# A change to a kernel

A Trainium2 kernel in raw Bass. Each change is traced through the code before it is run; then its result is given, and at the end why.

## The inputs

From the reference program:

~~~python
kernel_name = 'mk_conv_preact_d2_conv_nchw256_r2_3f93f1'
~~~

The reference program's inputs, by name, type and shape:

~~~text
x: float32 [2, 128, 32, 32]
L0_conv_Wq: float32 [8, 16, 16]
L0_conv_bq: float32 [8, 16]
L0_conv_Wk: float32 [8, 16, 16]
L0_conv_bk: float32 [8, 16]
L0_conv_Wv: float32 [8, 16, 16]
L0_conv_bv: float32 [8, 16]
L0_conv_Wp: float32 [8, 16, 16]
L0_conv_bp: float32 [8, 16]
L1_conv_conv_w: float32 [128, 1, 7, 7]
L1_conv_conv_b: float32 [128]
L1_conv_ln_g: float32 [128]
L1_conv_ln_b: float32 [128]
L1_conv_w1: float32 [128, 512]
L1_conv_b1: float32 [512]
L1_conv_w2: float32 [512, 128]
L1_conv_b2: float32 [128]
~~~

## The kernel

This version passes the check below. Parts that the changes do not touch are left out, as marked.

~~~python
from contextlib import ExitStack
import concourse.bass as bass
from concourse import mybir
F32 = mybir.dt.float32
BF16 = mybir.dt.bfloat16
F32R = mybir.dt.float32r
ACT = mybir.ActivationFunctionType
ALU = mybir.AluOpType
AX = mybir.AxisListType
P = 128
B = 2
HEADS, D = 8, 16
SIDE = 32
N = SIDE * SIDE
T = B * HEADS
NT = N // P
HALF = N // 2
PARTS = 2
TERMS = 3
# ... lines 20 to 26 stand in the diff
VW = 32
PR = 4
KS = 7
PAD = KS // 2
WIDE = SIDE + 2 * PAD
PADDED = WIDE * WIDE
SHIFTS = 4
CG = P // SHIFTS
# ... lines 35 to 40 left out
DVE_TAPS = (14, 12)
# ... lines 42 to 44 left out
POOL_TAPS = tuple(KS * KS - PE_TAPS[b] - DVE_TAPS[b] for b in range(B))
PIECES = ((0, 0, N), (1, 0, HALF), (1, HALF, N))
OUTPUTS = PIECES[:-1] + ((1, HALF, HALF + N // 4), (1, HALF + N // 4, N))
TOP = SIDE // 2 + PAD
GN_EPS = 1e-5
# ... lines 50 to 52 left out
C_SOON = V_B1 + FC
(C_WV, C_WP, C_ID, C_CENTRE, C_MEAN, C_ONES, C_MASK) = range(C_SOON, C_SOON + 7 * P, P)
C_TAPS = C_MASK + CG
C_CONV = C_TAPS + TAPS
C_END = C_CONV + KS * KS
# ... lines 58 to 84 stand in the diff
        def sem(name):
            return ctx.enter_context(nc.semaphore(name))
        xs = sb("xs", [P, B, N])
        xn = sb("xn", [P, B, N])
        w = sb("w", [P, C_END])
        bv = sb("bv", [P, 1])
        bout = sb("bout", [P, 1])
        hl = sb("hl", [P, B, 2, PARTS, N], F32R)
        qs = sb("qs", [P, CELLS * N], F32R)
        ks = sb("ks", [P, CELLS * N], F32R)
        minus = sb("minus", [PARTS, N])
        yc2 = sb("yc2", [P, B, N])
        diag = sb("diag", [P, N])
        va = sb("va", [P, T * NT * VW])
        pr = sb("pr", [P, PR, N])
        mx = sb("mx", [P, 2, NT])
        mparts = sb("mparts", [P, 2, PARTS * NT], F32R)
        mrows = sb("mrows", [PARTS * NT, 2, P], F32R)
        u = sb("u", [P, 2, 2 * P])
        rden = sb("rden", [P, 2, 4, 2])
        ot = sb("ot", [P, NT, T * D])
        oc = sb("oc", [P, B, N])
        x1 = xs
# ... lines 108 to 110 left out
        gn_tiles = [[sb(f"gn{k}_{n}", [P, m]) for n, m in (("stats", 12), ("chan", 2), ("dev", 1), ("spread", 1),
                                                           ("vareps", 1), ("rstd", 1), ("mean", 1))]
                    for k in range(2 * B)]
        variance = sb("variance", [P, len(PIECES), N // 4])
# ... lines 115 to 118 left out
        loaded = sb("loaded", [P, 1])
        warm = sb("warm", [P, HALF], BF16)
        b1s = sb("b1s", [P, FC])
        w1s = sb("w1s", [P, HID])
        w1g = sb("w1g", [P, HID])
# ... lines 124 to 134 stand in the diff
        acc_pool = spare[:, 2 * N:3 * N]
        product = spare[:, 3 * N:4 * N]
        products = [product, acc[1]]
        y = [xn[:, b, :] for b in range(B)]
        yc = [yc2[:, b, :] for b in range(B)]
        sq = y
        yn = yc2
        hid = [halves[0].rearrange("p (f n) -> p f n", f=FC), pr]
        fin = [oc[:, b, :] for b in range(B)]
        lower = ps[:, 4:6, :].rearrange("p a n -> p (a n)")
        upper = ps[:, 6:8, :].rearrange("p a n -> p (a n)")
        projected = [sm, [lower, upper]]
        conv_out = sm[0]
        centred = sm[1]
        mlp_out = lower
        def var_out(k):
            return sm[0][:, 0:quarter(k)] if k == 0 else pv[:, P * k:P * k + quarter(k)]
        def scale_out(k):
            return sm[1] if k == 0 else mi
        def quarter(k):
            return (PIECES[k][2] - PIECES[k][1]) // 4
        def tiles(k):
# ... lines 157 to 162 stand in the diff
        ones = w[:, C_ONES:C_ONES + P]
        def vec(c, n=1):
            return w[:, c:c + n]
        def image(tile):
            return tile.rearrange("p (a c) -> p a c", c=SIDE)
        def window(k, tap):
            _, lo, hi = PIECES[k]
# ... lines 170 to 175 left out
        def S(name, b=None):
            full = name if b is None else f"{name}_{b}"
            if full not in made:
                made[full] = sem(full)
            return made[full]
        s_ready = sem("s_ready")
        max_done = sem("max_done")
        m_step = sem("m_step")
        mt_ready = sem("mt_ready")
        mt_done = sem("mt_done")
        s_mrow = [sem(f"s_mrow{r}") for r in range(2)]
        st_ready = sem("st_ready")
        exp_done = sem("exp_done")
        pv_done = sem("pv_done")
        u_ready = sem("u_ready")
        ot_ready = sem("ot_ready")
# ... lines 192 to 199 stand in the diff
                v.wait_ge(*arrived(c))
                nc.vector.bn_stats(stats[:, 6 * c:6 * c + 6],
                                   source[:, c * HALF:(c + 1) * HALF]).then_inc(S("gn_stats"), 1)
            v.wait_ge(S("gn_stats"), 2 * n + 2)
            nc.vector.bn_aggr(chan[:, :], stats[:, :]).then_inc(S("gn_chan"), 1)
        def gn_spread(v, n):
# ... lines 206 to 212 stand in the diff
            nc.vector.scalar_tensor_tensor(out=spread[:, :], in0=dev[:, :], scalar=dev[:, 0:1], in1=chan[:, 1:2],
# ... lines 214 to 220 stand in the diff
            v.wait_ge(S("gn_rstd"), n + 1)
            if len(dest.shape) == 2:
                nc.vector.tensor_scalar(dest, source, mean[:, 0:1], rs[:, 0:1],
                                        ALU.subtract, ALU.mult).then_inc(done, 1)
            else:
                for c in range(2):
                    rows = slice(c * SIDE // 2, (c + 1) * SIDE // 2)
                    nc.vector.tensor_scalar(dest[:, rows, :], image(source)[:, rows, :], mean[:, 0:1], rs[:, 0:1],
# ... lines 229 to 239 stand in the diff
            g.wait_ge(S("gn_ve"), n + 1)
            nc.gpsimd.tensor_tensor(rs[:, :], ve[:, :], power[:, 0:1], ALU.pow).then_inc(S("gn_rstd"), 1)
        def stack(queue, i, t, n):
            order, dst = ((Q_ORDER, qs), (K_ORDER, ks))[i]
            queue.wait_ge(S(f"part{i}{n}", t // HEADS), 1)
            h = t % HEADS
            for g in range(TERMS):
                if order[g] == n:
                    queue.dma_start(
                        dst[rows_of(t) + g * D:rows_of(t) + (g + 1) * D, cell_of(t):cell_of(t) + N].bitcast(F32),
                        hl[h * D:(h + 1) * D, t // HEADS, i, n, :].bitcast(F32)).then_inc(S("stack", t), 16)
        @block.sync
        def _(sp):
            for c in range(2):
                cols = slice(c * HALF, (c + 1) * HALF)
                sp.dma_start(xs[:, 0, cols], x[0][:, cols]).then_inc(S(f"x_half{c}"), 16)
            sp.dma_start(w[:, 0:C_SOON], wpack[:, 0:C_SOON]).then_inc(S("w_soon"), 16)
            sp.dma_start(xs[:, 1, :], x[1]).then_inc(S("x_1"), 16)
            sp.dma_start(w[:, C_SOON:C_END], wpack[:, C_SOON:C_END]).then_inc(S("w"), 16)
            sp.dma_start(bv[:, :], bvrow.rearrange("a p -> p a")).then_inc(S("bv"), 16)
            for t in range(2):
                for n in range(PARTS):
                    stack(sp, 0, t, n)
            sp.wait_ge(S("minus"), 1)
            for r in range(2):
                sp.dma_start(
                    ks[r * GROUP_ROWS + STACK:r * GROUP_ROWS + ROWS, :].bitcast(F32).rearrange("p (a n) -> p a n", n=N),
                    minus[:, :].rearrange("p (a n) -> p a n", a=1).broadcast_to([PARTS, CELLS, N]))\
                    .then_inc(S("kones"), 16)
            for t in range(2, 4):
                for n in range(PARTS):
                    stack(sp, 0, t, n)
                    stack(sp, 1, t, n)
            sp.dma_start(w1s[:, :], w1).then_inc(S("w12"), 16)
            sp.dma_start(w2s[:, :, :], w2.rearrange("(f p) c -> p f c", p=P)).then_inc(S("w12"), 16)
            def row_max(s):
                sp.wait_ge(mt_done, s + 1)
                sp.dma_start(qs[rows_of(s) + STACK:rows_of(s) + ROWS, cell_of(s):cell_of(s) + N].bitcast(F32)
# ... lines 278 to 284 stand in the diff
            def replicate(b):
                ends = (0, TOP * WIDE, (SIDE + PE_ROWS[b] - 1) * WIDE)
                for h in range(2):
                    lo, hi = ends[h], ends[h + 1]
                    sp.wait_ge(S("xpad", b), h + 1)
                    sp.dma_start(pad_dram[b, :, lo + h * (SHIFTS - 1):hi + SHIFTS - 1],
                                 xpad[:, lo + h * (SHIFTS - 1):hi + SHIFTS - 1]).then_inc(S(f"pad_sent{h}", b), 16)
                for h in range(2):
                    lo, hi = ends[h], ends[h + 1]
                    sp.wait_ge(S(f"pad_sent{h}", b), 16)
                    if b:
                        sp.wait_ge(S("conv0", b - 1), 1)
                        sp.wait_ge(S("conv1", b - 1), 1)
                    for s in range(SHIFTS):
                        sp.dma_start(xr[s * CG:(s + 1) * CG, :, lo:hi],
# ... lines 300 to 302 left out
            for t in range(1, T):
                row_max(t)
                if t + 3 < T:
                    next_stack(t + 3)
                if t == FINISH + 3:
                    replicate(0)
            replicate(1)
            for k, (b, lo, hi) in enumerate(OUTPUTS):
                sp.wait_ge(S("fin"), k + 1)
                sp.dma_start(out[b][:, lo:hi], fin[b][:, lo:hi]).then_inc(S("out"), 16)
            sp.wait_ge(S("out"), 16 * len(OUTPUTS))
        @block.gpsimd
        def _(g):
# ... lines 316 to 320 left out
            nc.gpsimd.memset(va[:, :].rearrange("p (t v) -> p t v", v=VW)[:, :, D:D + 1], 1.0).then_inc(S("va0"), 1)
# ... lines 322 to 326 left out
            def split_max(s):
                r = s % 2
                if s >= 2:
                    g.wait_ge(mt_ready, s - 1)
                g.wait_ge(max_done, NT * s + NT)
                high, low = (mparts[:, r, n * NT:(n + 1) * NT] for n in range(PARTS))
                nc.gpsimd.tensor_copy(high, mx[:, r, :]).then_inc(m_step, 1)
                g.wait_ge(m_step, 2 * s + 1)
                nc.gpsimd.tensor_tensor(low, mx[:, r, :], high, ALU.subtract).then_inc(m_step, 1)
# ... lines 336 to 350 left out
            nc.gpsimd.tensor_scalar(w1g[:, :], w1s[:, :], vec(V_G), 0.0, ALU.mult, ALU.add).then_inc(S("w1g"), 1)
            def conv_taps(lo, hi):
                for k in range(lo, min(hi, POOL_TAPS[0])):
# ... lines 354 to 364 left out
                    else:
# ... lines 366 to 369 left out
                        nc.gpsimd.tensor_tensor(acc_pool, acc_pool, product, ALU.add).then_inc(S("pool_tap", 0), 1)
# ... lines 371 to 387 left out
            g.wait_ge(S("stack", T - 1), 16 * 2 * TERMS)
# ... lines 389 to 401 left out
        def _(a):
            a.wait_ge(S("power"), 2)
            nc.scalar.activation(loaded[:, :], zeros[:, 0:1], ACT.Exp).then_inc(S("loaded"), 1)
            a.wait_ge(S("w_soon"), 16)
            a.wait_ge(S("va0"), 2)
            def values(b):
                a.wait_ge(S("projv", b), 1)
                for c in range(2):
                    for j in range(4):
                        last = nc.scalar.activation(
                            va[:, :].rearrange("p (t j v) -> p j t v", j=NT, v=VW)
                            [:, 4 * c + j, b * HEADS:(b + 1) * HEADS, 0:D],
                            st[c][:, j * P:(j + 1) * P].rearrange("p (h d) -> p h d", d=D), ACT.Copy)
                last.then_inc(S("va", b), 1)
            for i in range(2):
                a.wait_ge(S(f"proj{i}", 0), 1)
                nc.scalar.activation(hl[:, 0, i, 0, :], sm[i], ACT.Identity, bias=vec(V_BQ + i))\
                    .then_inc(S(f"part{i}0", 0), 1)
            for t in range(2):
                for n in range(PARTS):
                    stack(nc.scalar, 1, t, n)
            values(0)
            for i in range(2):
                a.wait_ge(S(f"proj{i}", 1), 1)
                nc.scalar.activation(hl[:, 1, i, 0, :], projected[1][i], ACT.Identity, bias=vec(V_BQ + i))\
                    .then_inc(S(f"part{i}0", 1), 1)
                nc.scalar.activation(hl[:, 1, i, 1, :].bitcast(F32), projected[1][i], ACT.Identity, bias=vec(V_BQ + i))\
                    .then_inc(S(f"copied{i}"), 1)
            values(1)
            def copy_max(s):
# ... lines 432 to 438 stand in the diff
                    a.wait_ge(ot_ready, t - 1)
                nc.scalar.activation(u[:, t % 2, :], pv[:, 0:2 * P], ACT.Copy).then_inc(u_ready, 1)
            def head(t, also={}):
                for j in range(NT):
                    n = NT * t + j
                    for c in range(2):
# ... lines 445 to 464 stand in the diff
                nc.scalar.activation(sq[b][:, lo:hi], centred[:, lo:hi], ACT.Square).then_inc(S("sq"), 1)
                nc.scalar.activation(yc[b][:, lo:hi], centred[:, lo:hi], ACT.Copy).then_inc(S("yc"), 1)
            def gelus(k, first=0, end=FC):
                b, lo, hi = PIECES[k]
                for f in range(first, end):
                    a.wait_ge(S("hid"), FC * k + f + 1)
                    a.wait_ge(S("b1"), 1)
                    nc.scalar.activation(hid[b][:, f, lo:hi], sm[f % 2][:, lo:hi], ACT.Gelu,
                                         bias=b1s[:, f:f + 1]).then_inc(S("gelu"), 1)
            def first_products(lo, hi):
                for m in range(lo, min(hi, POOL_TAPS[0] - ALONE)):
# ... lines 476 to 478 left out
                    nc.scalar.activation(image(products[m % 2]), window(0, tap), ACT.Copy, scale=weight(tap))\
                        .then_inc(S("act_product", 0), 1)
            def half_products(h, lo, hi):
                for k in range(lo, min(hi, POOL_TAPS[1])):
# ... lines 483 to 485 left out
                    if k == 0:
                        dest = acc_pool[:, h * HALF:(h + 1) * HALF]
                    else:
                        m = (POOL_TAPS[1] - 1) * h + k - 1
                        if m >= 2:
                            a.wait_ge(S("pool_tap", 1), m - 1)
                        dest = product[:, m % 2 * HALF:(m % 2 + 1) * HALF]
# ... lines 493 to 499 stand in the diff
            gelus(0)
            half_products(0, 0, POOL_TAPS[1])
            half_products(1, 0, 5)
            ln_square(1)
            half_products(1, 5, POOL_TAPS[1])
            gelus(1, 0, 2)
            ln_square(2)
# ... lines 507 to 509 left out
        def _(v):
            def low_part(i):
                v.wait_ge(S(f"proj{i}", 0), 1)
                v.wait_ge(S(f"part{i}0", 0), 1)
                nc.vector.scalar_tensor_tensor(out=hl[:, 0, i, 1, :], in0=sm[i], scalar=vec(V_BQ + i),
                                               in1=hl[:, 0, i, 0, :].bitcast(F32), op0=ALU.add, op1=ALU.subtract)\
                    .then_inc(S(f"part{i}1", 0), 1)
            gn_stats(v, 0, xs[:, 0, :], lambda c: (S(f"x_half{c}"), 16))
            gn_spread(v, 0)
            gn_vareps(v, 0)
            gn_apply(v, 0, xs[:, 0, :], xn[:, 0, :], S("xn", 0))
            gn_stats(v, 1, xs[:, 1, :], lambda c: (S("x_1"), 16))
            gn_spread(v, 1)
            v.wait_ge(S("w_soon"), 16)
            low_part(0)
            gn_vareps(v, 1)
            low_part(1)
            gn_apply(v, 1, xs[:, 1, :], xn[:, 1, :], S("xn", 1))
            v.wait_ge(S("value_bias"), 1)
            nc.vector.tensor_tensor(bout[:, :], mi[:, 2 * B:2 * B + 1], vec(V_BP), ALU.add).then_inc(S("bout"), 1)
            def maxima(s, i):
# ... lines 531 to 557 stand in the diff
                b, first, end = PIECES[k]
                before = DVE_TAPS[b] * (k - b)
                sums = image(acc[b][:, first:end])
                for n in range(lo, DVE_TAPS[b] if hi is None else min(hi, DVE_TAPS[b])):
                    tap = PE_TAPS[b] + n
                    if n == 0:
                        v.wait_ge(S("xpad", b), 2)
                        if b == 0:
                            v.wait_ge(S("stack", T - 1), 16 * 2 * TERMS)
                        nc.vector.tensor_scalar(sums, window(k, tap), weight(tap), vec(V_CB), ALU.mult, ALU.add)\
                            .then_inc(S("dve_tap", b), 1)
                    else:
                        v.wait_ge(S("dve_tap", b), before + n)
                        nc.vector.scalar_tensor_tensor(out=sums, in0=window(k, tap), scalar=weight(tap), in1=sums,
                                                       op0=ALU.mult, op1=ALU.add).then_inc(S("dve_tap", b), 1)
            def conv_sum(k):
# ... lines 574 to 576 left out
                nc.vector.tensor_tensor(acc[b][:, lo:hi], acc[b][:, lo:hi], acc_pool[:, lo:hi], ALU.add)\
                    .then_inc(S("acc"), 1)
                v.wait_ge(S("acc"), k + 1)
                v.wait_ge(S(f"conv{lo // HALF}", b), 1)
                v.wait_ge(S(f"conv{hi // HALF - 1}", b), 1)
                nc.vector.tensor_tensor(y[b][:, lo:hi], conv_out[:, lo:hi], acc[b][:, lo:hi], ALU.add)\
                    .then_inc(S("y"), 1)
            def ln_copy(k):
                v.wait_ge(S("ln_var"), k + 1)
                nc.vector.tensor_copy(variance[:, k, 0:quarter(k)], var_out(k)).then_inc(S("ln_row"), 1)
            def ln_eps(k):
                v.wait_ge(S("ln_turned"), k + 1)
                nc.vector.tensor_scalar(vareps[:, k, 0:tiles(k)], var_turned(k), LN_EPS, None, ALU.add)\
                    .then_inc(S("ln_ve"), 1)
            def ln_diag(k):
# ... lines 592 to 594 left out
                nc.vector.tensor_tensor(
                    diag[:, 0:tiles(k) * P].rearrange("p (i c) -> p i c", c=P),
                    ident.rearrange("p (a c) -> p a c", a=1).broadcast_to([P, tiles(k), P]),
                    rstd[:, k, 0:tiles(k)].rearrange("p (i a) -> p i a", a=1).broadcast_to([P, tiles(k), P]), ALU.mult)\
# ... lines 599 to 603 left out
                nc.vector.tensor_tensor(yn[:, b, lo:hi], yc[b][:, lo:hi], scale_out(k)[:, 0:hi - lo], ALU.mult)\
                    .then_inc(S("yn"), 1)
            def output(k):
                for b, lo, hi in OUTPUTS[k:] if k == len(PIECES) - 1 else OUTPUTS[k:k + 1]:
# ... lines 608 to 626 stand in the diff
            conv_taps(0, 3, 5)
            normalise(T - 3)
            conv_taps(0, 5)
            conv_sum(0)
            normalise(T - 2)
# ... lines 632 to 635 left out
            normalise(T - 1)
            v.wait_ge(S("ot_T", 1), 2)
            nc.vector.tensor_copy(oc[:, 1, HALF:N], lower[:, HALF:N]).then_inc(S("oc_low"), 1)
            for c in range(2):
                v.wait_ge(S("projp", 1), c + 1)
                cols = slice(c * HALF, (c + 1) * HALF)
                nc.vector.scalar_tensor_tensor(out=x1[:, 1, cols], in0=lower[:, cols], scalar=bout[:, 0:1],
                                               in1=xs[:, 1, cols], op0=ALU.add, op1=ALU.add).then_inc(S("x1", 1), 1)
            gn_stats(v, B + 1, x1[:, 1, :], lambda c: (S("x1", 1), c + 1))
            gn_spread(v, B + 1)
            gn_vareps(v, B + 1)
# ... lines 647 to 649 left out
            gn_apply(v, B + 1, x1[:, 1, :], inner, S("xpad", 1))
# ... lines 651 to 670 left out
        def _(t_):
            def project(b, i, lo=0, hi=2):
                t_.wait_ge(S("xn", b), 1)
                if b:
                    t_.wait_ge(S("va", 0), 1)
                    t_.wait_ge(S("gn_ve"), B)
                    t_.wait_ge(S("bout"), 1)
                for c in range(lo, hi):
                    last = nc.tensor.matmul(projected[b][i][:, c * HALF:(c + 1) * HALF], vec(C_WQ + i * P, P),
                                            xn[:, b, c * HALF:(c + 1) * HALF], start=True, stop=True)
                if hi == 2:
                    last.then_inc(S(f"proj{i}", b), 1)
            def project_v(b, lo, hi):
# ... lines 684 to 686 left out
                for j in range(lo, hi):
                    o = st[j // 4][:, (j % 4) * P:(j % 4 + 1) * P]
                    last = nc.tensor.matmul(o, xn[:, b, j * P:(j + 1) * P], vec(C_WV, P), start=True, stop=True)
                if hi == NT:
                    last.then_inc(S("projv", b), 1)
            def value_bias():
                t_.wait_ge(S("bv"), 16)
                t_.wait_ge(S("w"), 16)
                t_.wait_ge(S("gn_ve"), B)
                nc.tensor.matmul(mi[:, 2 * B:2 * B + 1], vec(C_WP, P), bv[:, :], start=True, stop=True)\
                    .then_inc(S("value_bias"), 1)
            def keep_busy(n):
                for _ in range(n):
# ... lines 700 to 703 left out
            gn_pe_mean(t_, 0)
            keep_busy(2)
            gn_pe_var(t_, 0)
            keep_busy(5)
            project(0, 0)
            gn_pe_mean(t_, 1)
# ... lines 710 to 727 stand in the diff
                if c == 1:
# ... lines 729 to 760 stand in the diff
                t, j = divmod(n, NT)
                if j == 0 and t:
                    t_.wait_ge(u_ready, t)
                t_.wait_ge(exp_done, 2 * n + 2)
                for q in range(4):
                    last = nc.tensor.matmul(pv[q * VW:(q + 1) * VW, 0:2 * P], va[:, n * VW:(n + 1) * VW],
# ... lines 767 to 818 stand in the diff
                    project_v(0, 4 * i - 4, 4 * i)
                if s == 0 and i in (3, 4, 5, 6):
# ... lines 821 to 837 stand in the diff
                for m in range(lo, hi):
                    dy, e = m // SPAN, m % SPAN
                    at = (dy + half * SIDE // 2) * WIDE + e * SHIFTS
                    for g in range(GROUPS):
                        rows = xr[:, g, at:at + SIDE // 2 * WIDE].rearrange("p (a c) -> p a c", c=WIDE)
                        last = nc.tensor.matmul(conv_out[g * CG:(g + 1) * CG, half * HALF:(half + 1) * HALF],
                                                wt[:, g * KS * SPAN + m, :], rows[:, :, 0:SIDE],
                                                start=(m == 0), stop=(m == PE_RUNS[b] - 1))
                if hi == PE_RUNS[b]:
                    last.then_inc(S(f"conv{half}", b), 1)
            def first_bias():
                t_.wait_ge(S("w12"), 32)
                t_.wait_ge(S("wt"), 1)
                t_.wait_ge(max_done, NT * T)
                for f in range(FC):
                    last = nc.tensor.matmul(sm[1][:, f:f + 1], w1s[:, f * P:(f + 1) * P], vec(V_B), start=True, stop=True)
                last.then_inc(S("lnb"), 1)
            def banks(k):
                _, lo, hi = PIECES[k]
                return [slice(c, c + HALF) for c in range(lo, hi, HALF)]
            def centre_out(k):
# ... lines 859 to 861 left out
                for cols in banks(k):
                    last = nc.tensor.matmul(centred[:, cols], centre, y[b][:, cols], start=True, stop=True)
                last.then_inc(S("centred"), 1)
            def ln_var(k):
                b, lo, _ = PIECES[k]
# ... lines 867 to 869 left out
                for q in range(4):
                    last = nc.tensor.matmul(var_out(k)[q * VW:(q + 1) * VW, :], w[:, C_MEAN:C_MEAN + VW],
                                            sq[b][:, lo + q * quarter(k):lo + (q + 1) * quarter(k)],
                                            start=True, stop=True)
                last.then_inc(S("ln_var"), 1)
            def ln_turn(k):
                t_.wait_ge(S("ln_row"), k + 1)
                for n in range(quarter(k) // P):
                    last = nc.tensor.matmul(var_turned(k).rearrange("p (q n) -> p q n", n=quarter(k) // P)[:, :, n],
                                            variance[:, k, n * P:(n + 1) * P], ident[:, 0:P:VW],
                                            start=True, stop=True)
                last.then_inc(S("ln_turned"), 1)
            def ln_scale(k):
                t_.wait_ge(S("diag"), k + 1)
                t_.wait_ge(*((S("yn"), 2) if k == 2 else (S("yc"), k + 1)))
                for c in range(len(banks(k))):
                    last = nc.tensor.matmul(scale_out(k)[:, c * HALF:(c + 1) * HALF], ones,
                                            diag[:, c * HALF:(c + 1) * HALF], start=True, stop=True)
                last.then_inc(S("scale"), 1)
            def mlp(k, f, c=None):
# ... lines 890 to 893 left out
                elif f >= 2:
                    t_.wait_ge(S("gelu"), FC * k + f - 1)
                for n, cols in enumerate(banks(k)):
                    if c is None or c == n:
                        last = nc.tensor.matmul(sm[f % 2][:, cols], w1g[:, f * P:(f + 1) * P],
                                                yn[:, b, cols], start=True, stop=True)
                if c != 0:
                    last.then_inc(S("hid"), 1)
            def mlp_down(k, f):
                b = PIECES[k][0]
                t_.wait_ge(S("gelu"), FC * k + f + 1)
                if f == 0:
                    if k:
                        t_.wait_ge(S("fin"), 1)
                    else:
                        t_.wait_ge(S("x1", 1), 2)
                for cols in banks(k):
                    last = nc.tensor.matmul(mlp_out[:, cols], w2s[:, f, :], hid[b][:, f, cols],
# ... lines 912 to 924 stand in the diff
                last = nc.tensor.transpose(lower[:, i * P:(i + 1) * P], ot[:, i, P:2 * P], ident)
                if i % (NT // 2) == NT // 2 - 1:
                    last.then_inc(S("ot_T", 1), 1)
            for c, done in enumerate((S("oc", 1), S("oc_low"))):
                t_.wait_ge(done, 1)
                nc.tensor.matmul(lower[:, c * HALF:(c + 1) * HALF], vec(C_WP, P), oc[:, 1, c * HALF:(c + 1) * HALF],
# ... lines 931 to 934 left out
            gn_pe_mean(t_, B + 1)
            mlp(0, 2, 1)
            gn_pe_var(t_, B + 1)
# ... lines 938 to 944 left out
            centre_out(1)
            conv(1, 1, 1, 3)
            ln_var(1)
# ... lines 948 to 972 left out
def kernel(**inputs):
# ... lines 974 to 976 left out
    def get(name):
        return np.ascontiguousarray(inputs[name])
# ... lines 979 to 1016 left out
~~~

## The check

Each version is built for the chip and then run in the instruction-level simulator with its race detector on. The run must end, and the outputs must be finite and agree with the reference within bounds. A version can fail by a data race, a semaphore race, a deadlock, NaN or inf, wrong values, a read of memory that it has not written, or a refusal by the build. The simulator fills memory that was never written with NaN and refuses most reads of bytes that still belong to an earlier tile.

## Change 1, to the kernel above

~~~diff
--- before.py
+++ after.py
@@ -20,7 +20,7 @@
 STACK = TERMS * D
 ROWS = STACK + PARTS
 GROUP_ROWS = 64
-CELLS = 2
+CELLS = 3
 Q_ORDER = (0, 0, 1)
 K_ORDER = (0, 1, 0)
 SCALE = float(D) ** -0.5
@@ -58,27 +58,36 @@
 FINISH = HEADS + 1
 OT_AT = 128
 LAG = 1
-GAP = 3
-def maxima_plan():
-    tiles = [(s, i) for s in range(T) for i in range(NT)]
+THIRD = T - 2
+OC_AT, PROJ_AT, MEAN_AT, VAR_AT = 1, 5, 5, 7
+def uses_of_sm():
+    tiles = [("max", s, i) for s in range(T) for i in range(NT)]
     first = [tiles.pop(0) for _ in range(2 * NT - LAG)]
-    counts = [[1] * NT for _ in range(T)]
-    for j in range(LAG, LAG + GAP):
-        counts[FINISH][j] = 0
-    for t in range(FINISH + 1, FINISH + 3):
-        counts[t][NT - 1] = 2
-    return first, [[[tiles.pop(0) for _ in range(n) if tiles] for n in head] for head in counts]
-def max_turn(t):
-    return 3 if t <= FINISH else 6 if t == FINISH + 1 else 5
-def u_turn(t):
-    return 5 if t <= FINISH else 3
+    first.insert(NT + 2, ("turn", -1))
+    plan = []
+    for t in range(T):
+        for j in range(NT):
+            step = [tiles.pop(0)] if tiles else []
+            if j == LAG + 2 and t < THIRD:
+                step.append(("turn", t))
+            if t == FINISH:
+                step += [("oc",)] * (j == OC_AT) + [("proj",)] * (j == PROJ_AT)
+            if t == FINISH + 1:
+                step += [("mean",)] * (j == MEAN_AT) + [("var",)] * (j == VAR_AT)
+            plan.append(step)
+    return first, plan
 def rows_of(t):
     return t // 2 % 2 * GROUP_ROWS
 def cell_of(t):
-    return t % 2 * N
+    return (t // 4 * 2 + t % 2) % CELLS * N
+def last_in_cell(t):
+    return max(s for s in range(t) if rows_of(s) == rows_of(t) and cell_of(s) == cell_of(t))
 def build(nc, x, wpack, bvrow, ones3, w1, w2, out):
     pad_dram = nc.dram_tensor("pad_dram", (B, P, PADDED + SHIFTS), F32, kind="Internal").ap()
-    first_tiles, plan = maxima_plan()
+    first_uses, plan = uses_of_sm()
+    order = first_uses + [use for step in plan for use in step]
+    half_of = {use: n % 2 for n, use in enumerate(order)}
+    previous = {use: order[n - 2] for n, use in enumerate(order) if n >= 2}
     with ExitStack() as ctx:
         def sb(name, shape, dt=F32):
             return ctx.enter_context(nc.sbuf_tensor(name, shape, dt))
@@ -124,11 +133,18 @@
         w2s = sb("w2s", [P, FC, P])
         ps = ctx.enter_context(nc.psum_tensor("ps", [P, 8, HALF], F32))
         sm = [ps[:, 2 * i:2 * i + 2, :].rearrange("p a n -> p (a n)") for i in range(2)]
-        st = [ps[:, 4 + i, :] for i in range(2)]
+        st = [ps[:, b, :] for b in (4, 5, 7)]
         pv = ps[:, 6, :]
         mi = ps[:, 7, :]
-        mt = mi[0:PARTS * NT, 0:P]
-        otp = mi[:, OT_AT:OT_AT + 2 * P].rearrange("p (k q v) -> p q k v", q=4, v=VW)
+        def mt_of(s):
+            where = sm[half_of["turn", s - 1]] if s <= THIRD else mi
+            return where[0:PARTS * NT, 0:P]
+        def ut_of(t):
+            if t + 1 < THIRD:
+                return sm[half_of["turn", t + 1]][:, HALF:HALF + 2 * P]
+            return mi[:, OT_AT:OT_AT + 2 * P]
+        def otp_of(t):
+            return ut_of(t).rearrange("p (k q v) -> p q k v", q=4, v=VW)
         halves = [hl[:, b, :, :, :].rearrange("p i r n -> p (i r n)").bitcast(F32) for b in range(B)]
         spare = halves[1]
         acc = [spare[:, b * N:(b + 1) * N] for b in range(B)]
@@ -157,6 +173,8 @@
             return (PIECES[k][2] - PIECES[k][1]) // P
         def var_turned(k):
             return sm[0][:, HALF:HALF + NT] if k == 0 else pv[:, 3 * P + NT * k:3 * P + NT * k + tiles(k)]
+        def st_of(h):
+            return st[h % 3] if h < 2 * NT * THIRD else st[h % 2]
         ident = w[:, C_ID:C_ID + P]
         centre = w[:, C_CENTRE:C_CENTRE + P]
         group = w[:, C_GROUP:C_GROUP + P]
@@ -192,8 +210,10 @@
         rd_ready = sem("rd_ready")
         ot_done = sem("ot_done")
         block = ctx.enter_context(nc.Block())
-        def later(t, n):
-            return not isinstance(t, int) or t >= n
+        def gn_out(n, k):
+            if n == B:
+                return sm[half_of[("mean", "var")[k],]][:, 0:1]
+            return mi[:, 2 * n + k:2 * n + k + 1]
         def gn_stats(v, n, source, arrived):
             stats, chan, _, _, _, _, _ = gn_tiles[n]
             for c in range(2):
@@ -206,7 +226,7 @@
             _, chan, dev, spread, _, _, mean = gn_tiles[n]
             v.wait_ge(S("gn_mean"), n + 1)
             v.wait_ge(S("gn_chan"), n + 1)
-            nc.vector.tensor_copy(mean[:, :], mi[:, 2 * n:2 * n + 1]).then_inc(S("gn_mean2"), 1)
+            nc.vector.tensor_copy(mean[:, :], gn_out(n, 0)).then_inc(S("gn_mean2"), 1)
             v.wait_ge(S("gn_mean2"), n + 1)
             nc.vector.tensor_tensor(dev[:, :], chan[:, 0:1], mean[:, :], ALU.subtract).then_inc(S("gn_dev"), 1)
             v.wait_ge(S("gn_dev"), n + 1)
@@ -214,7 +234,7 @@
                                            op0=ALU.mult, op1=ALU.add).then_inc(S("gn_spread"), 1)
         def gn_vareps(v, n):
             v.wait_ge(S("gn_var"), n + 1)
-            nc.vector.tensor_scalar(gn_tiles[n][4][:, :], mi[:, 2 * n + 1:2 * n + 2], GN_EPS, None, ALU.add)\
+            nc.vector.tensor_scalar(gn_tiles[n][4][:, :], gn_out(n, 1), GN_EPS, None, ALU.add)\
                 .then_inc(S("gn_ve"), 1)
         def gn_apply(v, n, source, dest, done):
             rs, mean = gn_tiles[n][5:7]
@@ -229,11 +249,11 @@
                                             ALU.subtract, ALU.mult).then_inc(done, 1)
         def gn_pe_mean(t, n):
             t.wait_ge(S("gn_chan"), n + 1)
-            nc.tensor.matmul(mi[:, 2 * n:2 * n + 1], group, gn_tiles[n][1][:, 0:1], start=True, stop=True)\
+            nc.tensor.matmul(gn_out(n, 0), group, gn_tiles[n][1][:, 0:1], start=True, stop=True)\
                 .then_inc(S("gn_mean"), 1)
         def gn_pe_var(t, n):
             t.wait_ge(S("gn_spread"), n + 1)
-            nc.tensor.matmul(mi[:, 2 * n + 1:2 * n + 2], group, gn_tiles[n][3][:, :], start=True, stop=True)\
+            nc.tensor.matmul(gn_out(n, 1), group, gn_tiles[n][3][:, :], start=True, stop=True)\
                 .then_inc(S("gn_var"), 1)
         def gn_pool(g, n):
             ve, rs = gn_tiles[n][4:6]
@@ -278,7 +298,8 @@
                              .rearrange("r (i p) -> r i p", p=P),
                              mrows[:, s % 2, :].bitcast(F32)).then_inc(s_mrow[s % 2], 16)
             def next_stack(t):
-                sp.wait_ge(st_ready, 2 * NT * (t - 3))
+                if t not in (2, 3, 4, 6):
+                    sp.wait_ge(st_ready, 2 * NT * (last_in_cell(t) + 1))
                 for n in range(PARTS):
                     stack(sp, 0, t, n)
                     stack(sp, 1, t, n)
@@ -432,7 +453,7 @@
                 a.wait_ge(mt_ready, s + 1)
                 if s >= 2:
                     a.wait_ge(s_mrow[s % 2], 16 * (s // 2))
-                nc.scalar.activation(mrows[:, s % 2, :], mt, ACT.Copy).then_inc(mt_done, 1)
+                nc.scalar.activation(mrows[:, s % 2, :], mt_of(s), ACT.Copy).then_inc(mt_done, 1)
             def copy_u(t):
                 a.wait_ge(pv_done, NT * t + NT)
                 if t >= 2:
@@ -445,20 +466,20 @@
                         a.wait_ge(st_ready, 2 * n + c + 1)
                         if c == 0 and n >= PR:
                             a.wait_ge(pv_done, n - PR + 1)
-                        nc.scalar.activation(pr[:, n % PR, c * HALF:(c + 1) * HALF], st[c], ACT.Exp,
+                        nc.scalar.activation(pr[:, n % PR, c * HALF:(c + 1) * HALF], st_of(2 * n + c), ACT.Exp,
                                              scale=SCALE).then_inc(exp_done, 1)
                     if j == 0 and t:
                         copy_u(t - 1)
-                    if j == max_turn(t) and t + 1 < T:
+                    if j == LAG + 3 and t + 1 < T:
                         copy_max(t + 1)
                     if j in also:
                         also[j]()
             def copy_oc():
                 a.wait_ge(S("ot_T", 0), 1)
-                nc.scalar.activation(oc[:, 0, :], sm[0], ACT.Copy).then_inc(S("oc", 0), 1)
+                nc.scalar.activation(oc[:, 0, :], sm[half_of["oc",]], ACT.Copy).then_inc(S("oc", 0), 1)
             copy_max(0)
             for t in range(T - 2):
-                head(t, {LAG + 1: copy_oc} if t == FINISH else {})
+                head(t, {OC_AT + 1: copy_oc} if t == FINISH else {})
             def ln_square(k):
                 b, lo, hi = PIECES[k]
                 a.wait_ge(S("centred"), k + 1)
@@ -493,7 +514,7 @@
                     nc.scalar.activation(image(dest), window(1 + h, tap), ACT.Copy, scale=weight(tap))\
                         .then_inc(S("act_product", 1), 1)
             head(T - 2, {j: lambda m=j - 1: first_products(m, m + 1) for j in range(1, NT)})
-            head(T - 1, {3: lambda: ln_square(0)})
+            head(T - 1, {5: lambda: ln_square(0)})
             copy_u(T - 1)
             a.wait_ge(S("ot_T", 1), 1)
             nc.scalar.activation(oc[:, 1, 0:HALF], lower[:, 0:HALF], ACT.Copy).then_inc(S("oc", 1), 1)
@@ -531,27 +552,36 @@
                 v.wait_ge(s_ready, NT * s + (i + 1))
                 if i == 0 and s >= 2:
                     v.wait_ge(m_step, 2 * s - 2)
-                nc.vector.tensor_reduce(mx[:, s % 2, i:i + 1], sm[i % 2], AX.X, ALU.max).then_inc(max_done, 1)
+                nc.vector.tensor_reduce(mx[:, s % 2, i:i + 1], sm[half_of["max", s, i]], AX.X, ALU.max).then_inc(max_done, 1)
             def normalise(t):
                 r = t % 2
                 v.wait_ge(ot_ready, t + 1)
-                nc.vector.reciprocal(rden[:, r, :, :], otp[:, :, :, D]).then_inc(rd_ready, 1)
+                nc.vector.reciprocal(rden[:, r, :, :], otp_of(t)[:, :, :, D]).then_inc(rd_ready, 1)
                 v.wait_ge(rd_ready, t + 1)
                 nc.vector.tensor_tensor(
                     ot[:, :, t * D:(t + 1) * D].rearrange("p (q k) d -> p q k d", k=2),
-                    otp[:, :, :, 0:D],
+                    otp_of(t)[:, :, :, 0:D],
                     rden[:, r, :, :].rearrange("p q (k a) -> p q k a", a=1).broadcast_to([P, 4, 2, D]), ALU.mult).then_inc(ot_done, 1)
+            def use(kind, *of):
+                if kind == "max":
+                    maxima(*of)
+                elif kind == "turn" and of[0] >= 1:
+                    normalise(of[0] - 1)
+                elif kind == "proj":
+                    residual()
+                elif kind == "mean":
+                    gn_spread(v, B)
+                elif kind == "var":
+                    gn_vareps(v, B)
             def head(t, also={}):
                 for j in range(NT):
-                    for s, i in plan[t][j]:
-                        maxima(s, i)
-                    if j == u_turn(t) + 1 and t:
-                        normalise(t - 1)
+                    for given in plan[NT * t + j]:
+                        use(*given)
                     if j in also:
                         also[j]()
             def residual():
                 v.wait_ge(S("projp", 0), 1)
-                nc.vector.scalar_tensor_tensor(out=x1[:, 0, :], in0=sm[1], scalar=bout[:, 0:1], in1=xs[:, 0, :],
+                nc.vector.scalar_tensor_tensor(out=x1[:, 0, :], in0=sm[half_of["proj",]], scalar=bout[:, 0:1], in1=xs[:, 0, :],
                                                op0=ALU.add, op1=ALU.add).then_inc(S("x1", 0), 1)
             inner = xpad[:, 0:PADDED].rearrange("p (a c) -> p a c", c=WIDE)[:, PAD:PAD + SIDE, PAD:PAD + SIDE]
             def conv_taps(k, lo, hi=None):
@@ -608,19 +638,18 @@
                     v.wait_ge(S("mlp"), k + 1)
                     nc.vector.scalar_tensor_tensor(out=fin[b][:, lo:hi], in0=mlp_out[:, lo:hi], scalar=vec(V_B2),
                                                    in1=x1[:, b, lo:hi], op0=ALU.add, op1=ALU.add).then_inc(S("fin"), 1)
-            for s, i in first_tiles:
-                maxima(s, i)
+            for given in first_uses:
+                use(*given)
             def apply_mid():
                 v.wait_ge(S("xpad0"), 1)
                 gn_apply(v, B, x1[:, 0, :], inner, S("xpad", 0))
-            also = {FINISH: {LAG + GAP: residual},
-                    FINISH + 1: {4: lambda: gn_stats(v, B, x1[:, 0, :], lambda c: (S("x1", 0), 1))},
-                    FINISH + 2: {0: lambda: gn_spread(v, B), 2: lambda: gn_vareps(v, B), 4: apply_mid}}
+            also = {FINISH + 1: {1: lambda: gn_stats(v, B, x1[:, 0, :], lambda c: (S("x1", 0), 1))},
+                    FINISH + 2: {2: apply_mid}}
             for t in range(T - 2):
                 head(t, also.get(t, {}))
-            for tiles_of in plan[T - 2]:
-                for s, i in tiles_of:
-                    maxima(s, i)
+            for step in plan[NT * THIRD:]:
+                for given in step:
+                    use(*given)
             conv_taps(0, 0, 3)
             v.wait_ge(S("lnb"), 1)
             nc.vector.tensor_tensor(b1s[:, :], sm[1][:, 0:FC], vec(V_B1, FC), ALU.add).then_inc(S("b1"), 1)
@@ -710,18 +739,31 @@
             project(0, 1)
             gn_pe_var(t_, 1)
             keep_busy(9)
+            def free(given):
+                if given not in previous:
+                    return
+                kind, *of = previous[given]
+                if kind == "max":
+                    t_.wait_ge(max_done, NT * of[0] + of[1] + 1)
+                elif kind == "turn":
+                    t_.wait_ge(mt_done, of[0] + 2)
+                    if of[0] >= 1:
+                        t_.wait_ge(ot_done, of[0])
+                elif kind == "oc":
+                    t_.wait_ge(S("oc", 0), 1)
+                elif kind == "proj":
+                    t_.wait_ge(S("x1", 0), 1)
+                elif kind == "mean":
+                    t_.wait_ge(S("gn_mean2"), B + 1)
+                elif kind == "var":
+                    t_.wait_ge(S("gn_ve"), B + 1)
             def scores(s, i, c):
                 if c == 0:
-                    if NT * s + i >= 2:
-                        t_.wait_ge(max_done, NT * s + (i - 1))
+                    free(("max", s, i))
                     if i == 0:
                         t_.wait_ge(S("stack", s), 16 * 2 * TERMS)
-                    if (s, i) == (FINISH + 2, 0):
-                        t_.wait_ge(S("oc", 0), 1)
-                    if (s, i) == (FINISH + 2, 1):
-                        t_.wait_ge(S("x1", 0), 1)
                 rows = slice(rows_of(s), rows_of(s) + STACK)
-                last = nc.tensor.matmul(sm[i % 2][:, c * HALF:(c + 1) * HALF],
+                last = nc.tensor.matmul(sm[half_of["max", s, i]][:, c * HALF:(c + 1) * HALF],
                                         qs[rows, cell_of(s) + i * P:cell_of(s) + (i + 1) * P],
                                         ks[rows, cell_of(s) + c * HALF:cell_of(s) + (c + 1) * HALF],
                                         start=True, stop=True)
@@ -729,32 +771,24 @@
                     last.then_inc(s_ready, 1)
             def turn_max(s):
                 t_.wait_ge(m_step, 2 * s + 2)
-                if s >= 1:
-                    t_.wait_ge(mt_done, s)
-                before = s - 1 if u_turn(s - 1) < max_turn(s - 1) else s - 2
-                if before >= 1:
-                    t_.wait_ge(ot_done, before)
-                nc.tensor.transpose(mt, mparts[:, s % 2, :].bitcast(F32), ident).then_inc(mt_ready, 1)
+                nc.tensor.transpose(mt_of(s), mparts[:, s % 2, :].bitcast(F32), ident).then_inc(mt_ready, 1)
             def turn_u(t):
                 t_.wait_ge(u_ready, t + 1)
-                before = t + 3 if max_turn(t + 1) < u_turn(t + 1) else t + 2
-                t_.wait_ge(mt_done, min(before, T))
-                if t == FINISH + 1:
-                    t_.wait_ge(S("gn_ve"), B + 1)
-                if t >= 1:
-                    t_.wait_ge(ot_done, t)
                 for i in range(2):
-                    last = nc.tensor.transpose(mi[:, OT_AT + i * P:OT_AT + (i + 1) * P],
+                    last = nc.tensor.transpose(ut_of(t)[:, i * P:(i + 1) * P],
                                                u[:, t % 2, i * P:(i + 1) * P], ident)
                 last.then_inc(ot_ready, 1)
-            def scores_t(n, c):
+            def scores_t(h):
+                n, c = h // 2, h % 2
                 t, j = divmod(n, NT)
-                if n:
-                    t_.wait_ge(exp_done, 2 * n + c - 1)
+                if h >= 2 * NT * THIRD:
+                    t_.wait_ge(exp_done, h - 1)
+                elif h >= 3:
+                    t_.wait_ge(exp_done, h - 2)
                 if j == 0 and c == 0:
                     t_.wait_ge(s_mrow[t % 2], 16 * (t // 2 + 1))
                 rows = slice(rows_of(t), rows_of(t) + ROWS)
-                nc.tensor.matmul(st[c], ks[rows, cell_of(t) + j * P:cell_of(t) + (j + 1) * P],
+                nc.tensor.matmul(st_of(h), ks[rows, cell_of(t) + j * P:cell_of(t) + (j + 1) * P],
                                  qs[rows, cell_of(t) + c * HALF:cell_of(t) + (c + 1) * HALF],
                                  start=True, stop=True).then_inc(st_ready, 1)
             def times_v(n):
@@ -767,52 +801,59 @@
                                             pr[:, n % PR, 2 * P * q:2 * P * (q + 1)],
                                             start=(j == 0), stop=(j == NT - 1))
                 last.then_inc(pv_done, 1)
+            def other(kind, *of):
+                free((kind, *of))
+                if kind == "turn":
+                    turn_max(of[0] + 1)
+                    if of[0] >= 1:
+                        turn_u(of[0] - 1)
+                elif kind == "oc":
+                    finish_turn()
+                elif kind == "proj":
+                    finish_project()
+                elif kind == "mean":
+                    gn_pe_mean(t_, B)
+                elif kind == "var":
+                    gn_pe_var(t_, B)
             def head(t, also=()):
-                for j in range(NT):
-                    n = NT * t + j
-                    here = plan[t][j]
-                    if n + 1 < NT * T:
-                        scores_t(n + 1, 0)
-                    if here:
-                        scores(*here[0], 0)
-                    if n + 1 < NT * T:
-                        scores_t(n + 1, 1)
-                    if here:
-                        scores(*here[0], 1)
-                    if n:
-                        times_v(n - 1)
-                    if j == max_turn(t) and t + 1 < T:
-                        turn_max(t + 1)
-                    if j == u_turn(t) and t:
-                        turn_u(t - 1)
-                    for at, function, *given in also:
-                        if at == j:
-                            function(*given)
-                    for s, i in here[1:]:
-                        scores(s, i, 0)
-                        scores(s, i, 1)
+                for m in range(NT * t, NT * (t + 1), 2):
+                    given = plan[m] + plan[m + 1]
+                    halves = [(*use[1:], c) for use in given if use[0] == "max" for c in range(2)]
+                    for k in range(4):
+                        if 2 * m + 3 + k < 2 * NT * T:
+                            scores_t(2 * m + 3 + k)
+                        if k < len(halves):
+                            scores(*halves[k])
+                    for use in given:
+                        if use[0] != "max":
+                            other(*use)
+                    for j in (m, m + 1):
+                        times_v(j)
+                    for j in (m, m + 1):
+                        for at, function, *arguments in also:
+                            if NT * t + at == j:
+                                function(*arguments)
             def finish_turn():
                 t_.wait_ge(ot_done, HEADS)
-                t_.wait_ge(max_done, NT * (FINISH + 2) - 1)
                 for i in range(NT):
-                    last = nc.tensor.transpose(sm[0][:, i * P:(i + 1) * P], ot[:, i, 0:P], ident)
+                    last = nc.tensor.transpose(sm[half_of["oc",]][:, i * P:(i + 1) * P], ot[:, i, 0:P], ident)
                 last.then_inc(S("ot_T", 0), 1)
             def finish_project():
                 t_.wait_ge(S("oc", 0), 1)
-                t_.wait_ge(max_done, NT * (FINISH + 2))
                 for c in range(2):
-                    last = nc.tensor.matmul(sm[1][:, c * HALF:(c + 1) * HALF], vec(C_WP, P),
+                    last = nc.tensor.matmul(sm[half_of["proj",]][:, c * HALF:(c + 1) * HALF], vec(C_WP, P),
                                             oc[:, 0, c * HALF:(c + 1) * HALF], start=True, stop=True)
                 last.then_inc(S("projp", 0), 1)
-            def mid_mean():
-                t_.wait_ge(mt_done, FINISH + 3)
-                t_.wait_ge(ot_done, FINISH + 1)
-                gn_pe_mean(t_, B)
             for i in range(2):
                 t_.wait_ge(S(f"part{i}1", 0), 1)
             value_bias()
             keep_busy(10)
-            for s, i in first_tiles:
+            for kind, *of in first_uses:
+                if kind == "turn":
+                    t_.wait_ge(S("copied1"), 1)
+                    other(kind, *of)
+                    continue
+                s, i = of
                 for c in range(2):
                     scores(s, i, c)
                 if s == 0 and i in (1, 2):
@@ -821,17 +862,12 @@
                     project(1, (i - 3) // 2, (i - 3) % 2, (i - 3) % 2 + 1)
                 if (s, i) in ((0, 7), (1, 0), (1, 1)):
                     project_v(1, 3 * (i + 1) % 8 if s else 0, min(3 * (i + 2), 8) if s else 3)
-                if (s, i) == (1, 2):
-                    t_.wait_ge(S("copied1"), 1)
-                    turn_max(0)
             t_.wait_ge(S("kones"), 32)
             t_.wait_ge(S("va", 1), 1)
-            for c in range(2):
-                scores_t(0, c)
-            also = {FINISH: [(LAG, finish_turn), (LAG + 2, finish_project)],
-                    FINISH + 2: [(0, mid_mean), (2, gn_pe_var, t_, B)]}
-            for t in range(T - 2):
-                head(t, also.get(t, ()))
+            for h in range(3):
+                scores_t(h)
+            for t in range(THIRD):
+                head(t)
             def conv(b, half, lo, hi):
                 if lo == 0:
                     t_.wait_ge(S(f"rep{half}", b), 16 * SHIFTS)
@@ -912,13 +948,19 @@
                                             start=(f == 0), stop=(f == FC - 1), skip_group_check=True)
                 if f == FC - 1:
                     last.then_inc(S("mlp"), 1)
+            def turn_last_max():
+                t_.wait_ge(exp_done, 2 * NT * THIRD)
+                turn_max(T - 1)
+            def turn_u_of(t):
+                t_.wait_ge(mt_done, T)
+                t_.wait_ge(ot_done, t)
+                turn_u(t)
             units = PE_RUNS[0]
-            head(T - 2, also=[(1, first_bias)]
+            head(T - 2, also=[(1, first_bias), (LAG + 2, turn_last_max), (LAG + 4, turn_u_of, T - 3)]
                  + [(1 + n * 7 // (2 * units), conv, 0, n // units, n % units, n % units + 1) for n in range(2 * units)])
             head(T - 1,
-                 also=[(2, centre_out, 0), (4, ln_var, 0), (4, ln_turn, 0), (7, ln_scale, 0)])
-            times_v(NT * T - 1)
-            turn_u(T - 1)
+                 also=[(LAG + 2, turn_u_of, T - 2), (2, centre_out, 0), (4, ln_var, 0), (4, ln_turn, 0), (7, ln_scale, 0)])
+            turn_u_of(T - 1)
             mlp(0, 0, 0)
             t_.wait_ge(ot_done, T)
             for i in range(NT):
~~~

### Trace

1. Hunks in order.
 - `CELLS` 2→3: qs and ks grow by 4 KiB each.
 - `maxima_plan` becomes `uses_of_sm`, an ordered list of sm users; `cell_of` changes; `last_in_cell`, `half_of`, `previous` are new.
 - `st` gains bank 7; `mt_of`, `ut_of`, `otp_of` place transposes in sm or mi.
 - `st_of`, `gn_out` added; gn group B moves to sm.
 - `next_stack` wait changes.
 - ACT: `copy_max` at j=4, `copy_oc` at j=2, `ln_square(0)` at j=5.
 - DVE: `use` dispatch; `gn_stats`, `gn_spread`, `gn_vareps`, `apply_mid` move.
 - PE: `free`, `scores_t(h)`, `other`, head in pairs of steps, last turns guarded.

2. Plan by hand. `first` takes 15 tiles, (0,0) to (1,6); ("turn",-1) goes in at index 10, after (1,1). 113 tiles remain, one per step, so the last, (15,7), is in step 112 (head 14, j=0). Head t takes (t+1,7) at j=0 and (t+2,j-1) after. Others sit at odd j: turn 3, oc 1, proj 5, mean 5, var 7. Does PE issue in list order? It joins `plan[m] + plan[m + 1]` with m even and runs scores first; an odd-j entry follows both tiles, as in the list.

3. Does `free` cover each reader? turn t: `copy_max(t+1)` raises mt_done to t+2, and `normalise(t-1)` raises ot_done to t; the waits are `of[0] + 2` and `of[0]`. oc, proj, mean and var wait on oc, x1, gn_mean2≥3, gn_ve≥3. Those are the sole readers of those halves. mt is in the half's first bank and ut in the second, so ACT reading mt does not meet PE writing ut. The Trainium skill says two engines must not touch one PSUM bank and quadrant together; that is met.

4. First trips: turn -1 is in sm[0], previous user (1,0), waits max_done 9. (1,3) then waits mt_done 1. ACT reaches `copy_max(0)` after `values(1)`, which needs projv 1; its last part is issued at (1,1), ahead of the turn. copied1 needs only `project(1,1)`, finished at (0,6). No cycle.

5. Bank 7 as st[2]. Early users: gn 0 and 1, bout, upper. `project(1, …)` waits gn_ve≥2 and bout; copied1 is waited before turn -1. So `scores_t(2)` is clear. For h<224 the wait exp_done≥h-2 means exp h-3 is done, the slot's last reader. At 224 (bank 4, last reader 222) the wait is 223; at 225 (bank 5, reader 223) it is 224. mi as mt_of(15): `turn_last_max` waits exp_done 224, past h=221. Closed.

6. Middle trip, head t, group (4,5), m=8t+4. Could max j=5, waiting on turn t, hang? ACT needs `scores_t(2m)` and `scores_t(2m+1)`, issued earlier, before `copy_max(t+1)`; PE issued turn_max in group (2,3). Its m_step needs tile (t+1,7), from j=0. `scores_t(2m+6)` needs exp 2m+3, whose pr slot needs pv_done m-2, issued a group back. `copy_u(t-1)` needs times_v(8t-1), in the previous head. All closed.

7. Cells. Rows 0: heads 0,1,4,5,8,9,12,13 in cells 0,1,2,0,1,2,0,1. Rows 64: heads 2,3,6,7,10,11,14,15 in cells 0,1,2,0,1,2,0,1. Heads 2, 3, 4, 6 are fresh, matching the exclusion tuple. Head 5 waits st_ready 16 (head 0), 7 waits 48, 9 waits 80, 15 waits 176 (head 10). st_ready of a head's last matmul also covers its earlier score matmuls, since the skill states that matmuls complete in program order. Row-48 and 49 writes by `row_max(s)` follow `next_stack(s)` on the same queue. Does sync stall? Head 15 is requested after `row_max(12)`, made in head 11; head 10 is done by then. ks's minus rows are broadcast over CELLS, so cell 2 is written.

8. oc and proj in head 9: oc waits (11,7)'s max, then max j=3 waits oc. ACT copies oc at j=2; PE before that needs at most exps up to j=3 c=0 for `scores_t(2m+5)`, which come after the copy, and the transposes are already issued. proj frees for max j=7 through x1; DVE runs `residual` after max j=5. gn_stats at head 10 j=1 precedes mean at j=5; spread then feeds var at j=7. Closed.

9. `apply_mid` at head 11 j=2 waits gn_rstd 3 from GpSimd. The position of `gn_pool(g, B)` is left out. gn_ve now arrives earlier (head 10 j=7), and split_max(12) needs only (12,7), at head 11 j=0, before j=2. split_max(13) ahead of it would have blocked the old version too.

10. Tail. turn 13's half is freed by max (15,4); first_bias waits max_done 128 before conv writes sm[0], and is first in the list at j=1. `turn_u_of(13)` waits mt_done 16; ACT's copy_max(15) at j=4 has turn_last_max issued in group (2,3). In head 15 group (2,3) `scores_t(250)` needs exp 248 (j=4); ln_square(0) sits at j=5, so centre_out is reached. Group (4,5): `scores_t(254)` needs exp 252 (j=6), behind ln_square, which waits only on centred, issued already. `turn_u_of(14)` waits ot_done 14, from normalise(13), before conv_sum. times_v(127) falls in group m=126, so no extra call is missing.

11. Remaining: `half_of[("mean", "var")[k],]` makes a one-tuple key, which exists. Operands: reads of sm by ACT and DVE are PSUM reads, legal, with at most one PSUM tensor input. The space total cannot be formed because tile lines are left out; growth is 8 KiB. Names removed (`later`, `otp`, `mt`) do not appear in printed lines.

12. Weighing: the riskiest new access is `scores_t` into bank 7 beside mi's users, closed by bout, copied1 and the exp_done 224 wait. The riskiest hang is group (4,5), closed in steps 6 and 10. Residual doubt is SBUF space and the unseen GpSimd order. The forecast is a pass.

Verdict before the run: it passes the check (chance of passing: 81 in 100).

### Result

The version passed the check. It also gave the right result on a Trainium2 chip.

## Why change 1 passed

A near version deadlocked:

~~~text
DeadlockException: Deadlock detected!
simulate(): machine quiescent with 49 timeline(s) still parked — deadlock:
  core 0 I-1275: parked on SemWait { wait: SyncWait { sync_type: semaphore, id: 189, ant_name: Some("centred"), wait_mode: sem_ge_imm, wait_value: Some(1), wait_reg: None }, receive_overhead_ns: 8 }
  core 0 I-1843: parked on SemWait { wait: SyncWait { sync_type: semaphore, id: 111, ant_name: Some("ot_ready"), wait_mode: sem_ge_imm, wait_value: Some(15), wait_reg: None }, receive_overhead_ns: 7 }
[cut]
~~~

From that version to this one:

~~~diff
--- before.py
+++ after.py
@@ -515,5 +515,5 @@
                         .then_inc(S("act_product", 1), 1)
             head(T - 2, {j: lambda m=j - 1: first_products(m, m + 1) for j in range(1, NT)})
-            head(T - 1, {3: lambda: ln_square(0)})
+            head(T - 1, {5: lambda: ln_square(0)})
             copy_u(T - 1)
             a.wait_ge(S("ot_T", 1), 1)
~~~

The tightest place is head 15. PE now works in pairs of steps, and only after a group's four `scores_t` calls and two `times_v` calls does it run `centre_out`, listed as `(2, centre_out, 0)`.

In the group with m=122 those calls are h=247 to 250. From h=224 on the code waits `t_.wait_ge(exp_done, h - 1)`, so `scores_t(250)` needs exp_done 249. The 249th exponential belongs to j=4.

`head(T - 1, {5: lambda: ln_square(0)})` lets ACT finish j=4 and j=5 first, so PE reaches `centre_out(0)` and raises `centred`. In the next group h=254 needs exp_done 253, from j=6, which follows `ln_square(0)`; `centred` is issued by then.

With key 3, ACT stops after j=3 at exp_done 248 and waits for `centred`, while PE waits for 249. The near run's message shows a wait for `centred` 1, likely ACT's, and one for `ot_ready` 15, likely DVE's `normalise(T - 2)`, whose `turn_u_of` is queued later in that same group.

Before the change key 3 was safe: the old `scores_t(n + 1, c)` asked at j=2 for at most exp_done 246, which j=2 itself supplies. The rule comes from the code: two in-order instruction streams must not each wait for what the other issues later.

The trace in hindsight. Step 10 decided it: "`scores_t(250)` needs exp 248 (j=4); ln_square(0) sits at j=5, so centre_out is reached", the very cycle of the near version.

Step 8 is false in "oc waits (11,7)'s max": the user two places before oc is (10,7), so the wait is max_done 88. Step 6 is false in "issued a group back": pv_done m-2 comes with `times_v(m-3)`, two groups back. Neither changes the outcome. Step 12's "the riskiest hang is group (4,5)" misplaces it: the near version stops in group (2,3) of head 15.

Step 9 rested on left-out GpSimd lines; its remark on split_max(13) holds, since the old plan also reduced tile (13,7) only in head 12, after `apply_mid`. The pass settles that order for the simulator, and the build settles SBUF space.

To carry over. When an engine's loop is regrouped to issue several steps' waiting instructions before its side work, recompute the highest semaphore count the group needs, and check that no other engine's stream waits for that side work before supplying that count.
